# A change to a kernel

A Trainium2 kernel in Tile. Each change is traced through the code before it is run; then its result is given, and at the end why.

## The inputs

From the reference program:

~~~python
kernel_name = 'mk_hybrid_d4_jaxref_r8_8521d3'
~~~

The reference program's inputs, by name, type and shape:

~~~text
L0_attn_a_X: float32 [8, 512, 128]
L0_attn_a_Wq: float32 [128, 128]
L0_attn_a_Wv: float32 [128, 128]
L0_attn_a_q_norm_w: float32 [16, 8]
L0_attn_a_v_norm_w: float32 [16, 8]
L0_attn_b_Wq: float32 [128, 128]
L0_attn_b_Wk: float32 [128, 128]
L0_attn_b_Wv: float32 [128, 128]
L0_ffn_gate_w: float32 [8, 128]
L0_ffn_expert_bias: float32 [8]
L0_ffn_w_up: float32 [8, 512, 128]
L0_ffn_w_down: float32 [8, 128, 512]
L1_attn_a_Wqkv: float32 [128, 384]
L1_attn_a_bqkv: float32 [384]
L1_attn_a_Wout: float32 [128, 128]
L1_attn_a_bout: float32 [128]
L1_attn_b_Wk: float32 [128, 128]
L1_attn_b_Wq: float32 [128, 128]
L1_attn_b_Wv: float32 [128, 128]
L1_ffn_Wg: float32 [128, 8]
L1_ffn_bg: float32 [8]
L1_ffn_W1: float32 [8, 128, 512]
L1_ffn_b1: float32 [8, 512]
L1_ffn_W2: float32 [8, 512, 128]
L1_ffn_b2: float32 [8, 128]
L2_attn_a_Wq: float32 [128, 128]
L2_attn_a_bq: float32 [128]
L2_attn_a_Wk: float32 [128, 128]
L2_attn_a_bk: float32 [128]
L2_attn_a_Wv: float32 [128, 128]
L2_attn_a_bv: float32 [128]
L2_attn_a_Wo: float32 [128, 128]
L2_attn_a_bo: float32 [128]
L2_attn_b_w_qkv: float32 [128, 384]
L2_attn_b_w_proj: float32 [128, 128]
L2_attn_b_b_proj: float32 [128]
L2_attn_b_ln_gamma: float32 [128]
L2_attn_b_ln_beta: float32 [128]
L2_ffn_w_gate: float32 [352, 128]
L2_ffn_w_up: float32 [352, 128]
L2_ffn_w_down: float32 [128, 352]
L3_attn_a_qkv_w: float32 [384, 128]
L3_attn_a_qkv_b: float32 [384]
L3_attn_a_proj_w: float32 [128, 128]
L3_attn_a_proj_b: float32 [128]
L3_attn_b_w_norm_in: float32 [128]
L3_attn_b_w_norm_out: float32 [128]
L3_attn_b_router_w1: float32 [128, 64]
L3_attn_b_router_w2: float32 [64, 3]
L3_attn_b_router_b2: float32 [3]
L3_attn_b_ttt_w1: float32 [128, 32]
L3_attn_b_ttt_b1: float32 [32]
L3_attn_b_ttt_w2: float32 [32, 32]
L3_attn_b_ttt_b2: float32 [32]
L3_attn_b_lambdas: float32 [8]
L3_attn_b_slr_wq1: float32 [128, 32]
L3_attn_b_slr_wq2: float32 [128, 32]
L3_attn_b_slr_wk1: float32 [128, 32]
L3_attn_b_slr_wk2: float32 [128, 32]
L3_attn_b_slr_wv: float32 [128, 32]
L3_attn_b_slr_wo: float32 [32, 128]
L3_attn_b_slr_lam: float32 []
L3_attn_b_landmarks: float32 [64, 128]
L3_attn_b_mix_w: float32 [256, 128]
L3_attn_b_bus_compress: float32 [128, 128]
L3_attn_b_bus_expand: float32 [128, 128]
L3_attn_b_bus_publish: float32 [128, 128]
L3_ffn_w_gate: float32 [352, 128]
L3_ffn_w_up: float32 [352, 128]
L3_ffn_w_down: float32 [128, 352]
~~~

## The kernel

This version passes the check below. Parts that the changes do not touch are left out, as marked.

~~~python
from contextlib import ExitStack
import numpy as np
import concourse.bass as bass
import concourse.tile as tile
from concourse import mybir
from concourse.masks import make_identity
from concourse._compat import with_exitstack
F32 = mybir.dt.float32
BF16 = mybir.dt.bfloat16
I32 = mybir.dt.int32
AF = mybir.ActivationFunctionType
ALU = mybir.AluOpType
AX = mybir.AxisListType
P = 128
B, S, D, H, HD = 8, 512, 128, 16, 8
NT = S // P
EXPERTS, HID = 8, 512
FF = 352
CH = [(0, 128), (128, 128), (256, 96)]
NEG = -1e30
LN_EPS = 1e-5
C_MASK, C_LIN, C_BD, C_COS, C_SIN, C_ONE1, C_ONE8, C_RSEL, C_COSB, C_SINB, C_PRIO = (
    0, 512, 640, 768, 1280, 1792, 1793, 1794, 1798, 1862, 1926
)
N_CONST = C_PRIO + EXPERTS
def _constants():
    c = np.zeros((P, N_CONST), np.float32)
    p, f = np.arange(P)[:, None], np.arange(P)[None, :]
    c[:, C_MASK + 384 : C_MASK + 512] = np.where(f <= p, 0.0, NEG)
    c[:, C_LIN : C_LIN + P] = p <= f
    c[:, C_BD : C_BD + P] = p // HD == f // HD
    inv = (1.0 / np.float32(10000.0) ** (np.arange(0, HD, 2, dtype=np.float32) / HD)).astype(np.float32)
    ang = np.arange(S, dtype=np.float32)[:, None] * inv[None, :]
    cos = np.repeat(np.cos(ang), 2, axis=1).astype(np.float32)
    sin = np.repeat(np.sin(ang), 2, axis=1).astype(np.float32)
    sin[:, 0::2] *= -1.0
    c[:, C_COS : C_COS + S] = np.tile(cos.T, (H, 1))
    c[:, C_SIN : C_SIN + S] = np.tile(sin.T, (H, 1))
    c[:, C_ONE1] = np.arange(P) % 32 == 1
    c[:, C_ONE8] = np.arange(P) % 32 == 8
    for r in range(4):
        c[:, C_RSEL + r] = np.arange(P) % 32 // HD == r
    c[:, C_COSB : C_COSB + B * HD] = cos[:B].reshape(-1)
    c[:, C_SINB : C_SINB + B * HD] = sin[:B].reshape(-1)
    c[:, C_PRIO : C_PRIO + EXPERTS] = np.arange(EXPERTS, 0, -1)
    return c
def bc(ap, axis, n):
    ap = ap.unsqueeze(axis)
    shape = list(ap.shape)
    shape[axis] = n
    return ap.to_broadcast(shape)
class Net:
    def __init__(self, ctx, tc, a):
        self.tc, self.nc, self.a = tc, tc.nc, a
        nc = self.nc
        g = ctx.enter_context(tc.tile_pool(name="glob", bufs=1))
        self.g = g
        self.aw = ctx.enter_context(tc.tile_pool(name="aw", bufs=2))
        self.sm = ctx.enter_context(tc.tile_pool(name="small", bufs=3))
        psum = bass.MemoryType.PSUM
        self.p_sc = ctx.enter_context(tc.tile_pool(name="p_sc", bufs=2, space=psum))
        self.p_av = ctx.enter_context(tc.tile_pool(name="p_av", bufs=2, space=psum))
        self.p_m = ctx.enter_context(tc.tile_pool(name="p_m", bufs=2, space=psum))
        self.x = g.tile([P, B * NT, D], F32, name="x")
        self.xn = g.tile([P, B * NT, D], F32, name="xn")
        self.xT = g.tile([P, B * S], F32, name="xT")
        xd = a["X"].rearrange("b (t p) d -> p (b t) d", p=P)
        nc.sync.dma_start(self.xb(0), xd[:, 0:NT, :])
        self.c = g.tile([P, N_CONST], F32, name="consts")
        nc.scalar.dma_start(self.c, a["consts"])
        for b in range(1, B):
            nc.sync.dma_start(self.xb(b), xd[:, b * NT : (b + 1) * NT, :])
        self.ident = g.tile([P, P], F32, name="ident")
        make_identity(nc, self.ident)
        self.mhalf = g.tile([P, P], F32, name="mhalf")
        nc.gpsimd.memset(self.mhalf, -0.5)
        self.ones = g.tile([P, P], F32, name="ones")
        nc.gpsimd.memset(self.ones, 1.0)
        self.inv128 = g.tile([P, P], F32, name="inv128")
        nc.gpsimd.memset(self.inv128, 1.0 / P)
    def xb(self, b):
        return self.x[:, b * NT : (b + 1) * NT, :]
    def xnb(self, b):
        return self.xn[:, b * NT : (b + 1) * NT, :]
    def xTb(self, b):
        return self.xT[:, b * S : (b + 1) * S]
    def cc(self, at, n):
        return self.c[:, at : at + n]
    def sc(self):
        return self.p_sc.tile([P, 2, 512], F32, tag="sc", name="sc")
    def av(self):
        return self.p_av.tile([P, 512], F32, tag="av", name="av")
    def m(self):
        return self.p_m.tile([P, 512], F32, tag="m", name="m")
    def small(self, shape, tag):
        return self.sm.tile(shape, F32, tag=tag, name=tag)
    def weights(self, key):
        src = self.a[key]
        t = self.aw.tile([P, 1536], F32, tag="aw", name=key)
        self.nc.sync.dma_start(t[:, : src.shape[1]], src)
        return t
    def rows(self, key):
        src = self.a[key]
        t = self.aw.tile([P, 768], F32, tag="rows", name=key)
        self.nc.scalar.dma_start(t[:, : src.shape[1]], src.partition_broadcast(P))
        return t
    def add_x(self, b, what):
        self.nc.vector.tensor_tensor(self.xb(b), self.xb(b), what, ALU.add)
    def rsqrt(self, out, in_, eps, mul=None):
        nc = self.nc
        if mul is None:
            nc.gpsimd.tensor_scalar(out, in_, float(eps), None, ALU.add)
        else:
            nc.gpsimd.tensor_scalar(out, in_, float(mul), float(eps), ALU.mult, ALU.add)
        n = out.shape[-1]
        nc.gpsimd.tensor_tensor(out, out, self.mhalf[:, :n], ALU.pow)
    def stats(self, src, eps):
        nc = self.nc
        st = self.small([P, NT, 6], "bnst")
        mv = self.small([P, NT, 2], "bnmv")
        for t in range(NT):
            nc.vector.bn_stats(st[:, t, :], src[:, t, :])
            nc.vector.bn_aggr(mv[:, t, :], st[:, t, :])
        rs = self.small([P, NT], "rstd")
        self.rsqrt(rs, mv[:, :, 1], eps)
        return mv, rs
    def norm(self, out, src, eps=LN_EPS):
        mv, rs = self.stats(src, eps)
        for t in range(NT):
            self.nc.vector.tensor_scalar(
                out[:, t, :], src[:, t, :], mv[:, t, 0:1], rs[:, t : t + 1], ALU.subtract, ALU.mult
            )
    def transposed(self, out, src, act=False):
        nc = self.nc
        pt = self.m()
        for t in range(NT):
            nc.tensor.transpose(pt[:, t * P : (t + 1) * P], src[:, t, :], self.ident)
        if act:
            nc.scalar.copy(out, pt)
        else:
            nc.vector.tensor_copy(out, pt)
    def ln(self, b, transpose=True):
        self.norm(self.xnb(b), self.xb(b))
        if transpose:
            self.transposed(self.xTb(b), self.xnb(b))
    def project(self, pool, attn, w, tag):
        nc = self.nc
        aT = pool.tile([P, S], F32, tag="attnT", name=f"attnT{tag}")
        self.transposed(aT, attn, act=True)
        o = self.av()
        for t in range(NT):
            nc.tensor.matmul(
                o[:, t * P : (t + 1) * P], lhsT=aT[:, t * P : (t + 1) * P], rhs=w, start=True, stop=True
            )
        return o.rearrange("p (t d) -> p t d", t=NT)
    def linear_attention(self):
        nc = self.nc
        w = self.weights("l0a_w")
        nw = self.rows("l0a_rows")
        with self.tc.tile_pool(name="l0a", bufs=2) as pool:
            for b in range(B):
                self.ln(b)
                xT, xn = self.xTb(b), self.xnb(b)
                ps = self.sc()
                for t in range(NT):
                    nc.tensor.matmul(
                        ps[:, t // 2, (t % 2) * 256 : (t % 2) * 256 + 256],
                        lhsT=xT[:, t * P : (t + 1) * P],
                        rhs=w[:, 0:256],
# ... lines 170 to 172 left out
                flat = ps.rearrange("p a n -> p (a n)")
                sq = pool.tile([P, NT * 256], F32, tag="sq", name="sq")
                nc.scalar.activation(sq, flat, AF.Square)
                ss = pool.tile([P, P], F32, tag="ss", name="ss")
                nc.vector.tensor_reduce(ss, sq.rearrange("p (n d) -> p n d", d=HD), AX.X, ALU.add)
                rs = pool.tile([P, P], F32, tag="rs", name="rs")
                self.rsqrt(rs, ss, 1e-8, 1.0 / HD)
                qv = pool.tile([P, NT, 256], F32, tag="qv", name="qv")
                nc.vector.tensor_tensor(
                    qv.rearrange("p t (n d) -> p (t n) d", d=HD),
                    flat.rearrange("p (n d) -> p n d", d=HD),
                    bc(rs, 2, HD),
                    ALU.mult,
                )
                nc.vector.tensor_tensor(qv, qv, bc(nw[:, 0:256], 1, NT), ALU.mult)
                qT = pool.tile([P, S], F32, tag="qT", name="qT")
                self.transposed(qT, qv[:, :, 0:P], act=True)
                kT = pool.tile([P, 4, S], F32, tag="kT", name="kT")
                for r in range(4):
                    nc.vector.tensor_scalar(
                        kT[:, r, :], xT, self.cc(C_RSEL + r, 1), None, ALU.mult
                    )
                o = self.av()
                state = None
                for t in range(NT):
                    tok = slice(t * P, (t + 1) * P)
                    es = []
                    for half in range(2):
                        s = self.sc()
                        for jj in range(2):
                            rows = slice(32 * (2 * half + jj), 32 * (2 * half + jj) + 32)
                            for r in range(4):
                                nc.tensor.matmul(
                                    s[:, jj, r * P : (r + 1) * P],
                                    lhsT=kT[rows, r, tok],
                                    rhs=qT[rows, tok],
                                    start=True,
                                    stop=True,
                                )
                        e = pool.tile([P, 8, P], F32, tag="lin_e", name="lin_e", bufs=4)
                        nc.vector.tensor_tensor(
                            e,
                            s.rearrange("p j (r q) -> p (j r) q", r=4),
                            bc(self.cc(C_LIN, P), 1, 8),
                            ALU.mult,
                        )
                        es.append(e)
                    if state is not None:
                        nc.tensor.matmul(o[:, tok], lhsT=qT[:, tok], rhs=state, start=True, stop=False)
                    for h in range(H):
                        nc.tensor.matmul(
                            o[:, t * P + h * HD : t * P + (h + 1) * HD],
                            lhsT=es[h // 8][:, h % 8, :],
                            rhs=qv[:, t, P + h * HD : P + (h + 1) * HD],
                            start=state is None,
                            stop=state is None or h == H - 1,
                        )
                    if t < NT - 1:
                        kv = self.m()
                        nc.tensor.matmul(
                            kv[:, 0:P], lhsT=xn[:, t, :], rhs=qv[:, t, P:256], start=True, stop=True
                        )
                        new = pool.tile([P, P], F32, tag="state", name="state", bufs=4)
                        nc.vector.tensor_tensor(new, kv[:, 0:P], self.cc(C_BD, P), ALU.mult)
                        if state is not None:
                            nc.vector.tensor_tensor(new, new, state, ALU.add)
                        state = new
                self.add_x(b, o.rearrange("p (t d) -> p t d", t=NT))
    def moe_load(self, key):
        nc, a = self.nc, self.a
        n = EXPERTS * HID
        w1 = self.moe_pool.tile([P, n], F32, tag="w1", name=f"{key}_w1")
        w2 = self.moe_pool.tile([P, n], F32, tag="w2", name=f"{key}_w2")
        for q in range(4):
            cols = slice(q * n // 4, (q + 1) * n // 4)
            nc.gpsimd.dma_start(w1[:, cols], a[f"{key}_w1"][:, cols])
            nc.gpsimd.dma_start(w2[:, cols], a[f"{key}_w2"][:, cols])
        wide = a[f"{key}_small"].shape[1]
        s = self.moe_pool.tile([P, 48], F32, tag="wsmall", name=f"{key}_small")
        nc.gpsimd.dma_start(s[:, :wide], a[f"{key}_small"])
        r = self.moe_pool.tile([P, EXPERTS], F32, tag="wrow", name=f"{key}_row")
        nc.gpsimd.dma_start(r, a[f"{key}_row"].partition_broadcast(P))
        return w1, w2, s, r
    def first_max(self, w, tag):
        nc = self.nc
        mx = self.small([P, NT], f"mx{tag}")
        nc.vector.tensor_reduce(mx, w, AX.X, ALU.max)
        key = self.small([P, NT, EXPERTS], f"key{tag}")
        nc.vector.tensor_tensor(key, w, bc(mx, 2, EXPERTS), ALU.is_equal)
        nc.vector.tensor_tensor(key, key, bc(self.cc(C_PRIO, EXPERTS), 1, NT), ALU.mult)
        km = self.small([P, NT], f"km{tag}")
        nc.vector.tensor_reduce(km, key, AX.X, ALU.max)
        one = self.small([P, NT, EXPERTS], f"one{tag}")
        nc.vector.tensor_tensor(one, key, bc(km, 2, EXPERTS), ALU.is_equal)
        return mx, one
    def gates(self, pool, b, small, row, top2):
        nc = self.nc
        ps = self.m()
        pl = ps[:, 0 : NT * EXPERTS].rearrange("p (t e) -> p t e", t=NT)
        for t in range(NT):
            nc.tensor.matmul(
                pl[:, t, :],
                lhsT=self.xTb(b)[:, t * P : (t + 1) * P],
                rhs=small[:, 0:EXPERTS],
                start=True,
                stop=True,
            )
        w = self.small([P, NT, EXPERTS], "gate_w")
        nc.vector.tensor_tensor(w, pl, bc(row, 1, NT), ALU.add)
        if top2:
            mx = self.small([P, NT], "gate_mx")
            nc.vector.tensor_reduce(mx, w, AX.X, ALU.max)
            nc.vector.tensor_tensor(w, w, bc(mx, 2, EXPERTS), ALU.subtract)
            nc.scalar.activation(w, w, AF.Exp)
            sm = self.small([P, NT], "gate_sm")
            nc.vector.tensor_reduce(sm, w, AX.X, ALU.add)
            nc.vector.reciprocal(sm, sm)
            nc.vector.tensor_tensor(w, w, bc(sm, 2, EXPERTS), ALU.mult)
            m1, one1 = self.first_max(w, "a")
            rest = self.small([P, NT, EXPERTS], "gate_rest")
# ... lines 293 to 303 left out
        pt = self.m()
        for t in range(NT):
            nc.tensor.transpose(pt[0:EXPERTS, t * P : (t + 1) * P], w[:, t, :], self.ident)
        gT = pool.tile([EXPERTS, S], F32, tag="gT", name="gT")
        nc.vector.tensor_copy(gT, pt[0:EXPERTS, :])
        return gT
    def moe(self, ws, first):
        nc = self.nc
        w1, w2, small, row = ws
        with self.tc.tile_pool(name="moe", bufs=2) as pool:
            pick = pool.tile([EXPERTS, EXPERTS * P], F32, tag="pick", name="pick", bufs=1)
# ... lines 315 to 317 left out
            for b in range(B):
# ... lines 319 to 323 left out
                acc = pool.tile([P, S], F32, tag="acc", name="acc")
                for e in range(EXPERTS):
                    h = pool.tile([P, 4, S], F32, tag="h", name="h")
# ... lines 327 to 344 left out
                    gb = pool.tile([P, S], F32, tag="gb", name="gb")
# ... lines 346 to 352 left out
                    part = acc if e == 0 else pool.tile([P, S], F32, tag="part", name="part")
# ... lines 354 to 366 left out
                if first:
                    o = pool.tile([P, NT, D], F32, tag="o", name="o")
# ... lines 369 to 373 left out
    def max_pass(self, pool, qbf, kbf, qpad, causal):
        nc = self.nc
        nm = pool.tile([P, NT, 16], F32, tag="nm", name="nm")
        for g in range(4):
            for t in range(NT):
                n = (t + 1) * P if causal else S
                for half in range(2):
                    s = self.sc()
                    for jj in range(2):
# ... lines 383 to 391 left out
                        if causal:
                            junk = pool.tile([P, S], BF16, tag="junk", name="junk")
# ... lines 394 to 406 left out
        pt = self.m()
        for t in range(NT):
            nc.tensor.transpose(pt[0:16, t * P : (t + 1) * P], nm[:, t, :], self.ident)
        mT = pool.tile([16, S], F32, tag="mT", name="mT")
# ... lines 411 to 413 left out
    def exp_pass(self, pool, g, qpad, kpad, vaug, scale, causal, bufs=3):
        nc = self.nc
        acc = self.av()
        for t in range(NT):
            at = t * P if causal else 0
            n = S - at
            for half in range(2):
# ... lines 421 to 431 left out
                e = pool.tile([P, 2, S], F32, tag="e", name="e", bufs=bufs)
# ... lines 433 to 452 left out
        aT = pool.tile([P, S], F32, tag="avT", name="avT")
        nc.vector.tensor_copy(aT, acc)
        pt = self.m()
# ... lines 456 to 459 left out
    def one_over(self, o, eps=None):
        den = self.small([P, NT, 4], "den")
        if eps is None:
            self.nc.vector.reciprocal(den, o[:, :, :, 8])
        else:
            self.nc.vector.tensor_scalar(den, o[:, :, :, 8], eps, None, ALU.add)
            self.nc.vector.reciprocal(den, den)
        return den
    def mha(self, key, rope, biases, eps=None, post=None):
        nc, a = self.nc, self.a
        w = self.weights(f"{key}_w")
        rows = self.rows(f"{key}_rows")
        if biases:
            cols = self.aw.tile([P, 4], F32, tag="cols", name=f"{key}_cols")
            nc.scalar.dma_start(cols, a[f"{key}_cols"])
        with self.tc.tile_pool(name=f"{key}_fix", bufs=1) as fix, self.tc.tile_pool(
            name=f"{key}_p", bufs=2
        ) as pool:
            bufs = []
            for i in range(2):
                qpad = fix.tile([P, 4, S], F32, tag=f"qpad{i}", name=f"qpad{i}")
                kpad = fix.tile([P, 4, S], F32, tag=f"kpad{i}", name=f"kpad{i}")
                qbf = fix.tile([P, 4, S], BF16, tag=f"qbf{i}", name=f"qbf{i}")
                kbf = fix.tile([P, 4, S], BF16, tag=f"kbf{i}", name=f"kbf{i}")
                vaug = fix.tile([P, NT, H, 32], F32, tag=f"vaug{i}", name=f"vaug{i}")
# ... lines 485 to 491 left out
            def spread(dst, src, eng):
                for g in range(4):
                    eng.dma_start(dst[0:P:4, g, :], src[32 * g : 32 * g + 32, :])
            def prepare(b):
# ... lines 496 to 498 left out
                for which, pad, padbf in ((0, qpad, qbf), (1, kpad, kbf)):
                    nat = pool.tile([P, S], F32, tag="nat", name="nat")
# ... lines 501 to 503 left out
                    if rope:
                        pr = self.m()
                        nc.tensor.matmul(pr, lhsT=w[:, at + P : at + 2 * P], rhs=xT, start=True, stop=True)
                        rot = pool.tile([P, S], F32, tag="rot", name="rot")
# ... lines 508 to 516 left out
                    natbf = pool.tile([P, S], BF16, tag="natbf", name="natbf")
# ... lines 518 to 541 left out
            def attend(b):
                qpad, kpad, _, _, vaug = bufs[b % 2]
                attn = pool.tile([P, NT, D], F32, tag="attn", name="attn")
# ... lines 545 to 555 left out
                out = pool.tile([P, NT, D], F32, tag="attn", name="out")
# ... lines 557 to 565 left out
    def post_norm(self, pool, b, out, rows):
        nc = self.nc
        nc.gpsimd.tensor_tensor(out, out, self.xnb(b), ALU.add)
        y = pool.tile([P, NT, D], F32, tag="attnT", name="y")
        self.norm(y, out)
        nc.vector.tensor_tensor(y, y, bc(rows[:, 2 * P : 3 * P], 1, NT), ALU.mult)
        nc.vector.tensor_tensor(y, y, bc(rows[:, 3 * P : 4 * P], 1, NT), ALU.add)
        return y
    def block_attention(self):
        nc = self.nc
        w = self.weights("l0b_w").rearrange("p (a g c) -> p a g c", a=3, g=16)
        with self.tc.tile_pool(name="l0b", bufs=2) as pool:
            def prepare(b):
# ... lines 579 to 581 left out
                for which, tag in ((0, "qpad"), (1, "kpad"), (2, "vpad")):
                    pad = pool.tile([P, 4, S], F32, tag=tag, name=tag, bufs=1 if which == 2 else 2)
# ... lines 584 to 604 left out
                qbf = pool.tile([P, 4, S], BF16, tag="qbf", name="qbf", bufs=1)
                kbf = pool.tile([P, 4, S], BF16, tag="kbf", name="kbf", bufs=1)
                nc.gpsimd.tensor_copy(qbf, qpad)
                nc.gpsimd.tensor_copy(kbf, kpad)
                vaug = pool.tile([P, NT, H, 32], F32, tag="vaug", name="vaug")
# ... lines 610 to 619 left out
            def attend(b, qpad, kpad, vaug):
                on = pool.tile([P, 4, 4, NT, HD], F32, tag="on", name="on", bufs=1)
# ... lines 622 to 630 left out
                y = pool.tile([P, NT, D], F32, tag="y", name="y")
# ... lines 632 to 667 left out
    def batch_attention(self):
        nc = self.nc
        w = self.weights("l1a_w")
        rows = self.rows("l1a_rows")
        n = NT * D
        with self.tc.tile_pool(name="l1a", bufs=1) as fix, self.tc.tile_pool(name="l1a_p", bufs=2) as pool:
            qk = fix.tile([P, 2, B, n], F32, tag="qk", name="qk")
            v = fix.tile([P, B, n], F32, tag="v", name="v")
            sc = fix.tile([P, B, NT * H, B], F32, tag="scores", name="scores")
            nc.gpsimd.memset(sc, NEG)
            for b in range(B):
                self.ln(b)
                for t in range(NT):
# ... lines 681 to 691 left out
                    r1 = pool.tile([P, 32, HD], F32, tag="r1", name="r1")
                    r2 = pool.tile([P, 32, HD], F32, tag="r2", name="r2")
# ... lines 694 to 707 left out
            for k in range(B):
                for i in range(k, B, 4):
                    m = min(4, B - i)
                    prod = pool.tile([P, 4, n], F32, tag="prod", name="prod")
# ... lines 712 to 719 left out
            for i in range(0, B, 4):
                s = sc[:, i : i + 4].rearrange("p i h k -> p (i h) k")
                mx = pool.tile([P, 4 * NT * H], F32, tag="mx", name="mx")
# ... lines 723 to 728 left out
            for k in range(B):
                for i in range(k, B, 4):
# ... lines 731 to 736 left out
                    else:
                        prod = pool.tile([P, 4, n], F32, tag="prod", name="prod")
# ... lines 739 to 742 left out
            for b in range(B):
                o = self.project(pool, qk[:, 1, b].rearrange("p (t d) -> p t d", t=NT), w[:, 640:768], "l1a")
                out = pool.tile([P, NT, D], F32, tag="out", name="out")
                nc.vector.tensor_tensor(out, o, bc(rows[:, 640:768], 1, NT), ALU.add)
                self.add_x(b, out)
    def single_head(self):
        nc = self.nc
        w = self.weights("l1b_w")
        scale = D**-0.5
        with self.tc.tile_pool(name="l1b", bufs=2) as pool:
            for b in range(B):
                self.ln(b)
                xT = self.xTb(b)
                qT = pool.tile([P, S], F32, tag="qT", name="qT")
                kT = pool.tile([P, S], F32, tag="kT", name="kT")
                v = pool.tile([P, NT, D], F32, tag="v", name="v")
# ... lines 759 to 767 left out
                for t in range(NT):
# ... lines 769 to 773 left out
                    sm = pool.tile([P, S], F32, tag="sm", name="sm")
# ... lines 775 to 785 left out
                    eT = pool.tile([P, S], F32, tag="eT", name="eT")
# ... lines 787 to 794 left out
    def quantize(self, pool, t, n, rows=P):
# ... lines 796 to 800 left out
        def scratch(tag, w=wide):
            return pool.tile([P, w], F32, tag=tag, name=tag)
        sc = scratch("q_sc", wide // 16)[:rows, :nb]
        nc.vector.tensor_reduce(sc, blocks, AX.X, ALU.max, apply_absolute_value=True)
# ... lines 805 to 825 left out
    def fp4_weights(self, key):
        nc, a = self.nc, self.a
        gu = self.ffn_pool.tile([P, 2 * FF], F32, tag="fp4_gu", name=f"{key}_gu")
        dn = self.ffn_pool.tile([P, 3, P], F32, tag="fp4_dn", name=f"{key}_dn")
        with self.tc.tile_pool(name=f"{key}_raw", bufs=1) as pool:
            for k, name in enumerate(("gate", "up")):
                raw = pool.tile([P, 3, P], F32, tag=name, name=name)
# ... lines 833 to 841 left out
            raw = pool.tile([P, FF], F32, tag="down", name="down")
# ... lines 843 to 849 left out
    def fp4_ffn(self, ws):
        nc = self.nc
        gu, dn = ws
        with self.tc.tile_pool(name="fp4", bufs=2) as pool:
            def widen(b):
# ... lines 855 to 859 left out
                h = pool.tile([P, NT * FF], F32, tag="h", name="h")
                for t in range(NT):
# ... lines 862 to 870 left out
                    sg = pool.tile([P, FF], F32, tag="sg", name="sg")
# ... lines 872 to 875 left out
            def narrow(b, h):
                hT = pool.tile([P, 3, S], F32, tag="hT", name="hT")
# ... lines 878 to 898 left out
    def hybrid(self):
        nc, a = self.nc, self.a
        w = self.weights("l3b_w")
        rows = self.rows("l3b_rows")
# ... lines 903 to 907 left out
        with self.tc.tile_pool(name="l3b", bufs=1) as fix, self.tc.tile_pool(name="l3b_p", bufs=2) as pool:
            route = fix.tile([P, B], F32, tag="route", name="route")
            lamT = fix.tile([P, S], F32, tag="lamT", name="lamT")
            nc.vector.memset(lamT, 0.0)
            nc.vector.tensor_scalar(lamT, lamT, lam, None, ALU.add)
            keep = fix.tile([P, 1], F32, tag="keep", name="keep")
            nc.vector.tensor_scalar(keep, lam, -1.0, 1.0, ALU.mult, ALU.add)
            nlam = fix.tile([P, 1], F32, tag="nlam", name="nlam")
            nc.vector.tensor_scalar(nlam, rows[:, 259:260], -1.0, None, ALU.mult)
            last = fix.tile([P, B], F32, tag="last", name="last")
            def rms(src, out, wrow):
                ss = self.small([P, NT], "rms_ss")
                for t in range(NT):
                    junk = pool.tile([P, D], F32, tag="junk", name="junk")
                    nc.scalar.activation(junk, src[:, t, :], AF.Square, accum_out=ss[:, t : t + 1])
                rs = self.small([P, NT], "rms_rs")
                self.rsqrt(rs, ss, 1.1920929e-07, 1.0 / D)
                for t in range(NT):
                    nc.vector.scalar_tensor_tensor(
                        out[:, t, :], src[:, t, :], rs[:, t : t + 1], wrow, ALU.mult, ALU.mult
                    )
            for b in range(B):
                self.ln(b, transpose=False)
                xr = pool.tile([P, NT, D], F32, tag="xr", name="xr")
# ... lines 932 to 936 left out
            def softmax(s, p, n, scale):
                nm = self.small([P, 1], "sx_nm")
                nc.vector.tensor_reduce(nm[0:p], s, AX.X, ALU.max, negate=True)
                if scale != 1.0:
                    nc.vector.tensor_scalar(nm[0:p], nm[0:p], scale, None, ALU.mult)
                tot = self.small([P, 1], "sx_tot")
                out = pool.tile([P, 64], F32, tag="sx", name="sx")
                nc.scalar.activation(out[0:p, 0:n], s, AF.Exp, bias=nm[0:p], scale=scale, accum_out=tot[0:p])
                nc.vector.reciprocal(tot[0:p], tot[0:p])
                nc.vector.tensor_scalar(out[0:p, 0:n], out[0:p, 0:n], tot[0:p], None, ALU.mult)
                return out
            ps = self.m()
            nc.tensor.matmul(ps[0:64, 0:B], lhsT=r1, rhs=route, start=True, stop=True)
            hid = fix.tile([64, B], F32, tag="hid", name="hid")
# ... lines 951 to 953 left out
            lg = fix.tile([B, 3], F32, tag="lg", name="lg")
            nc.vector.tensor_tensor(lg, ps[0:B, 0:3], rows[0:B, 256:259], ALU.add)
            probs = softmax(lg, B, 3, 1.0)
            p12 = fix.tile([B, 1], F32, tag="p12", name="p12")
            nc.vector.tensor_tensor(p12, probs[0:B, 1:2], probs[0:B, 2:3], ALU.add)
            spread = fix.tile([B, 2, B], F32, tag="spread", name="spread")
# ... lines 960 to 969 left out
            gate = fix.tile([P, 2, B], F32, tag="gate", name="gate")
# ... lines 971 to 976 left out
            aT = fix.tile([64, B], F32, tag="aT", name="aT")
# ... lines 978 to 980 left out
            arc = fix.tile([P, B], F32, tag="arc", name="arc")
            nc.vector.tensor_tensor(arc, ps[:, 0:B], gate[:, 1, :], ALU.mult)
            scale = 32**-0.5
            for b in range(B):
                xT = self.xTb(b)
                qT = pool.tile([64, S], F32, tag="qT", name="qT")
                kT = pool.tile([64, S], F32, tag="kT", name="kT")
# ... lines 988 to 991 left out
                v = pool.tile([P, NT, 32], F32, tag="v", name="v")
# ... lines 993 to 1002 left out
                AT = pool.tile([P, NT, S], F32, tag="AT", name="AT")
                for t in range(NT):
# ... lines 1005 to 1013 left out
                    e = pool.tile([P, 2, S], F32, tag="e", name="e")
# ... lines 1015 to 1037 left out
                ctx = pool.tile([32, S], F32, tag="ctx", name="ctx")
# ... lines 1039 to 1041 left out
                u = pool.tile([P, S], F32, tag="u", name="u")
                nc.vector.tensor_scalar(u, xT, keep, None, ALU.mult)
                mixed = pool.tile([P, S], F32, tag="mixed", name="mixed")
# ... lines 1045 to 1056 left out
                o = pool.tile([P, NT, D], F32, tag="o", name="o")
# ... lines 1058 to 1074 left out
                wide = pool.tile([P, P], F32, tag="wide", name="wide")
# ... lines 1076 to 1080 left out
    def run(self, out, first=0, upto=16):
        moe_layers = [
            self.linear_attention,
            lambda: self.moe(self.experts, True),
            self.block_attention,
            lambda: self.moe(self.experts, True),
            self.batch_attention,
            lambda: self.moe(self.experts, False),
            self.single_head,
            lambda: self.moe(self.experts, False),
        ]
        layers = [
            lambda: self.mha("l2a", True, True, eps=1e-8),
            lambda: self.fp4_ffn(self.ffn),
            lambda: self.mha("l2b", False, False, post=self.post_norm),
            lambda: self.fp4_ffn(self.ffn),
            lambda: self.mha("l3a", True, True),
            lambda: self.fp4_ffn(self.ffn),
            self.hybrid,
            lambda: self.fp4_ffn(self.ffn),
        ]
        with self.tc.tile_pool(name="moe_w", bufs=1) as self.moe_pool:
            for n in range(first, min(upto, 8)):
                if n % 4 == 0 or n == first:
                    self.experts = self.moe_load(f"moe{n // 4}")
                moe_layers[n]()
        with self.tc.tile_pool(name="ffn_w", bufs=1) as self.ffn_pool:
            for n in range(max(first, 8), upto):
                if n % 4 == 0 or n == first:
                    self.ffn = self.fp4_weights(f"l{n // 4}f")
                layers[n - 8]()
        od = out.rearrange("b (t p) d -> p (b t) d", p=P)
        for b in range(B):
            self.nc.sync.dma_start(od[:, b * NT : (b + 1) * NT, :], self.xb(b))
@with_exitstack
def net_kernel(ctx: ExitStack, tc: tile.TileContext, a, out, first=0, upto=16):
    Net(ctx, tc, a).run(out, first, upto)
def _packed(i):
    f = {k: np.asarray(v) for k, v in i.items()}
    swap = np.arange(D) ^ 1
    def cat(*parts):
        return np.concatenate([np.asarray(p) for p in parts], axis=1)
    def row(*parts):
        return np.concatenate([np.asarray(p).reshape(-1) for p in parts])[None, :]
    def low(p):
        out = np.zeros((P, p.shape[1]), np.float32)
        out[: p.shape[0]] = p
        return out
    d = {"X": f["L0_attn_a_X"], "consts": _constants()}
    d["pick"] = np.repeat(np.eye(EXPERTS, dtype=np.float32), P, axis=1)
    d["l0a_w"] = cat(f["L0_attn_a_Wq"].T, f["L0_attn_a_Wv"].T)
    d["l0a_rows"] = row(f["L0_attn_a_q_norm_w"], f["L0_attn_a_v_norm_w"])
    pad = np.zeros((P, 3, 16, 32), np.float32)
    for k, name in enumerate(("Wq", "Wk", "Wv")):
        wt = f[f"L0_attn_b_{name}"].T.reshape(D, 16, 8)
        if k < 2:
            pad[:, k, :, 0:32:4] = wt
        else:
            pad[:, k, :, 0:8] = wt
    d["l0b_w"] = pad.reshape(P, -1)
    d["moe0_w1"] = f["L0_ffn_w_up"].transpose(2, 0, 1).reshape(P, -1)
    d["moe0_w2"] = f["L0_ffn_w_down"].reshape(EXPERTS, D, 4, P).transpose(3, 0, 2, 1).reshape(P, -1)
    d["moe0_small"] = f["L0_ffn_gate_w"].T
    d["moe0_row"] = row(f["L0_ffn_expert_bias"])
    d["moe1_w1"] = f["L1_ffn_W1"].transpose(1, 0, 2).reshape(P, -1)
    d["moe1_w2"] = f["L1_ffn_W2"].reshape(EXPERTS, 4, P, D).transpose(2, 0, 1, 3).reshape(P, -1)
    b1 = f["L1_ffn_b1"].reshape(EXPERTS, 4, P).transpose(2, 0, 1).reshape(P, -1)
    d["moe1_small"] = cat(f["L1_ffn_Wg"], b1, f["L1_ffn_b2"].T)
    d["moe1_row"] = row(f["L1_ffn_bg"])
    w, bq = f["L1_attn_a_Wqkv"], f["L1_attn_a_bqkv"]
    d["l1a_w"] = cat(w, w[:, 0:128][:, swap], w[:, 128:256][:, swap], f["L1_attn_a_Wout"])
    d["l1a_rows"] = row(bq, bq[0:128][swap], bq[128:256][swap], f["L1_attn_a_bout"])
    d["l1b_w"] = cat(f["L1_attn_b_Wq"], f["L1_attn_b_Wk"], f["L1_attn_b_Wv"])
    def rope_layer(key, wq, wk, wv, wo, bq, bk, bv, bo):
        d[f"{key}_w"] = cat(wq.T, wq.T[:, swap], wk.T, wk.T[:, swap], wv.T, wo.T)
        d[f"{key}_cols"] = np.stack([bq, bq[swap], bk, bk[swap]], axis=1)
        d[f"{key}_rows"] = row(bv, bo)
    rope_layer("l2a", *(f[f"L2_attn_a_{n}"] for n in ("Wq", "Wk", "Wv", "Wo", "bq", "bk", "bv", "bo")))
    w, bq = f["L3_attn_a_qkv_w"], f["L3_attn_a_qkv_b"]
# ... lines 1160 to 1164 left out
    b_proj = f["L2_attn_b_b_proj"]
    d["l2b_rows"] = row(np.zeros_like(b_proj), b_proj, f["L2_attn_b_ln_gamma"], f["L2_attn_b_ln_beta"])
    for key, name in (("l2f", "L2"), ("l3f", "L3")):
        for part in ("gate", "up", "down"):
            d[f"{key}_{part}"] = f[f"{name}_ffn_w_{part}"]
    h = {k[len("L3_attn_b_") :]: v for k, v in f.items() if k.startswith("L3_attn_b_")}
    d["l3b_w"] = cat(
        h["slr_wq1"], h["slr_wq2"], h["slr_wk1"], h["slr_wk2"], h["slr_wv"], h["router_w1"],
        h["mix_w"][:D], h["mix_w"][D:], h["bus_compress"], h["bus_publish"], h["bus_expand"],
        h["landmarks"].T, np.repeat(h["lambdas"], 16)[:, None],
        low(h["slr_wo"]), low(h["landmarks"]), low(h["router_w2"]),
    )
    d["l3b_rows"] = row(h["w_norm_in"], h["w_norm_out"], h["router_b2"], h["slr_lam"])
    return {k: np.ascontiguousarray(v) for k, v in d.items()}
def kernel(**inputs):
    import concourse.bacc as _bacc
    from concourse.bass_utils import run_bass_kernel_spmd as _run
    nc = _bacc.Bacc("TRN2", target_bir_lowering=False, num_devices=1)
    arrays, args = {}, {}
    for name, a in _packed(inputs).items():
        arrays[f"in_{name}"] = a
        args[name] = nc.dram_tensor(f"in_{name}", a.shape, mybir.dt.from_np(a.dtype), kind="ExternalInput").ap()
    out = nc.dram_tensor("out_0", (B, S, D), F32, kind="ExternalOutput").ap()
# ... lines 1188 to 1192 left out
~~~

## The check

Each version is built for the chip and then run in the instruction-level simulator with its race detector on. The run must end, and the outputs must be finite and agree with the reference within bounds. A version can fail by a data race, a semaphore race, a deadlock, NaN or inf, wrong values, a read of memory that it has not written, or a refusal by the build. The simulator fills memory that was never written with NaN and refuses most reads of bytes that still belong to an earlier tile. Tile gives a tile its slot at its first write; tiles of one tag take their slots in the order in which the code first writes them, while other ready work may be reordered; a deadlock over slots is found when the kernel is built.

## Change 1, to the kernel above

~~~diff
--- before.py
+++ after.py
@@ -156,88 +156,203 @@
     def linear_attention(self):
         nc = self.nc
         w = self.weights("l0a_w")
-        nw = self.rows("l0a_rows")
-        with self.tc.tile_pool(name="l0a", bufs=2) as pool:
-            for b in range(B):
-                self.ln(b)
-                xT, xn = self.xTb(b), self.xnb(b)
-                ps = self.sc()
-                for t in range(NT):
+        with self.tc.tile_pool(name="l0a", bufs=2) as pool, self.tc.tile_pool(
+            name="l0a_fix", bufs=1
+        ) as fix, self.tc.manual_schedule():
+            cols = fix.tile([P, 2], F32, tag="cols", name="l0a_cols")
+            nc.scalar.dma_start(cols, self.a["l0a_cols"])
+            pick = fix.tile([P, 4], F32, tag="pick", name="l0a_pick")
+            nc.vector.tensor_scalar(pick, self.cc(C_RSEL, 4), cols[:, 0:1], None, ALU.mult)
+            vms = []
+            for i in range(2):
+                vm = fix.tile([P, NT, 4, P], F32, tag=f"vm{i}", name=f"vm{i}")
+                nc.gpsimd.memset(vm, 0.0)
+                vms.append(vm)
+            def diagonal(vm, t):
+                v = vm[:, t].rearrange("p r c -> p (r c)")
+                return bass.AP(
+                    tensor=v.tensor, offset=v.offset, ap=[list(v.ap[0]), [136, 4], [32, 4], [1, HD]]
+                )
+            def begin_steps(b, box):
+                xT = self.xTb(b)
+                vm = vms[b % 2]
+                def project(half):
+                    ps = self.av()
+                    box["ps", half] = ps
+                    for k in range(2):
+                        t = 2 * half + k
+                        nc.tensor.matmul(
+                            ps[:, k * 256 : (k + 1) * 256],
+                            lhsT=xT[:, t * P : (t + 1) * P],
+                            rhs=w[:, 0:256],
+                            start=True,
+                            stop=True,
+                        )
+                    if half == 0:
+                        box["ss"] = pool.tile([P, P], F32, tag="ss", name="ss")
+                    sq = pool.tile([P, 512], F32, tag="sq", name="sq")
+                    nc.scalar.activation(sq, ps, AF.Square)
+                    nc.vector.tensor_reduce(
+                        box["ss"][:, half * 64 : (half + 1) * 64],
+                        sq.rearrange("p (n d) -> p n d", d=HD),
+                        AX.X,
+                        ALU.add,
+                    )
+                def scales():
+                    ss = box["ss"]
+                    nc.vector.tensor_scalar(ss, ss, 1.0 / HD, 1e-8, ALU.mult, ALU.add)
+                    r = pool.tile([P, P], F32, tag="r", name="r")
+                    nc.scalar.activation(r, ss, AF.Sqrt)
+                    r0 = pool.tile([P, P], F32, tag="r0", name="r0")
+                    nc.vector.reciprocal(r0, r)
+                    nc.vector.tensor_tensor(r, r0, r0, ALU.mult)
+                    nc.vector.scalar_tensor_tensor(r, r, -0.5, ss, ALU.mult, ALU.mult)
+                    nc.vector.scalar_tensor_tensor(r, r, 1.5, r0, ALU.add, ALU.mult)
+                    box["r"] = r.rearrange("p (t n) -> p t n", t=NT)
+                def normalise(half):
+                    ps = box["ps", half].rearrange("p (t n d) -> p t n d", t=2, d=HD)
+                    r = box["r"][:, 2 * half : 2 * half + 2, :]
+                    if half == 0:
+                        box["q"] = pool.tile([P, NT, P], F32, tag="q", name="q")
+                    nc.vector.tensor_tensor(
+                        box["q"][:, 2 * half : 2 * half + 2, :].rearrange("p t (n d) -> p t n d", d=HD),
+                        ps[:, :, 0:H, :],
+                        bc(r[:, :, 0:H], 3, HD),
+                        ALU.mult,
+                    )
+                    for k in range(2):
+                        nc.vector.tensor_tensor(
+                            diagonal(vm, 2 * half + k),
+                            ps[:, k, H:32, :].rearrange("p (j r) d -> p r j d", j=4),
+                            bc(r[:, k, H:32].rearrange("p (j r) -> p r j", j=4), 3, HD),
+                            ALU.mult,
+                        )
+                def queries():
+                    pt = self.m()
+                    for t in range(NT):
+                        nc.tensor.transpose(pt[:, t * P : (t + 1) * P], box["q"][:, t, :], self.ident)
+                    qm = pool.tile([P, NT, 4, P], F32, tag="qm", name="qm")
+                    box["qm"] = qm
+                    box["qT"] = pool.tile([P, S], F32, tag="qT", name="qT")
+                    v = pt.rearrange("p (t q) -> p t q", t=NT)
+                    for r in range(4):
+                        nc.scalar.activation(qm[:, :, r, :], v, AF.Copy, scale=pick[:, r : r + 1])
+                    nc.scalar.activation(box["qT"], pt, AF.Copy, scale=cols[:, 0:1])
+                return [
+                    lambda: self.norm(self.xnb(b), self.xb(b)),
+                    lambda: self.transposed(xT, self.xnb(b), act=True),
+                    lambda: project(0),
+                    lambda: project(1),
+                    scales,
+                    lambda: normalise(0),
+                    lambda: normalise(1),
+                    queries,
+                ]
+            def chunk_steps(b, box):
+                xT, xn, vm = self.xTb(b), self.xnb(b), vms[b % 2]
+                def scores(t):
+                    tok = slice(t * P, (t + 1) * P)
+                    ss = [self.sc() for _ in range(2)]
+                    for j in range(4):
+                        rows = slice(32 * j, 32 * j + 32)
+                        nc.tensor.matmul(
+                            ss[j // 2][:, j % 2, :],
+                            lhsT=xT[rows, tok],
+                            rhs=box["qm"][rows, t].rearrange("p r q -> p (r q)"),
+                            start=True,
+                            stop=True,
+                        )
+                    es = [pool.tile([P, 8, P], F32, tag=f"e{k}", name=f"e{k}") for k in range(2)]
+                    box["e", t] = es
+                    nc.vector.tensor_tensor(
+                        es[0], ss[0].rearrange("p j (r q) -> p (j r) q", r=4), bc(self.cc(C_LIN, P), 1, 8), ALU.mult
+                    )
+                    nc.scalar.copy(es[1], ss[1].rearrange("p j (r q) -> p (j r) q", r=4))
+                    nc.gpsimd.affine_select(
+                        out=es[1],
+                        in_=es[1],
+                        pattern=[[0, 8], [1, P]],
+                        compare_op=ALU.is_ge,
+                        fill=0.0,
+                        base=0,
+                        channel_multiplier=-1,
+                    )
+                def carry(t):
+                    kv = self.m()
                     nc.tensor.matmul(
-                        ps[:, t // 2, (t % 2) * 256 : (t % 2) * 256 + 256],
-                        lhsT=xT[:, t * P : (t + 1) * P],
-                        rhs=w[:, 0:256],
+                        kv[:, 0:P],
+                        lhsT=xn[:, t, :],
+                        rhs=diagonal(vm, t).rearrange("p r j d -> p j r d"),
                         start=True,
                         stop=True,
                     )
-                flat = ps.rearrange("p a n -> p (a n)")
-                sq = pool.tile([P, NT * 256], F32, tag="sq", name="sq")
-                nc.scalar.activation(sq, flat, AF.Square)
-                ss = pool.tile([P, P], F32, tag="ss", name="ss")
-                nc.vector.tensor_reduce(ss, sq.rearrange("p (n d) -> p n d", d=HD), AX.X, ALU.add)
-                rs = pool.tile([P, P], F32, tag="rs", name="rs")
-                self.rsqrt(rs, ss, 1e-8, 1.0 / HD)
-                qv = pool.tile([P, NT, 256], F32, tag="qv", name="qv")
-                nc.vector.tensor_tensor(
-                    qv.rearrange("p t (n d) -> p (t n) d", d=HD),
-                    flat.rearrange("p (n d) -> p n d", d=HD),
-                    bc(rs, 2, HD),
-                    ALU.mult,
-                )
-                nc.vector.tensor_tensor(qv, qv, bc(nw[:, 0:256], 1, NT), ALU.mult)
-                qT = pool.tile([P, S], F32, tag="qT", name="qT")
-                self.transposed(qT, qv[:, :, 0:P], act=True)
-                kT = pool.tile([P, 4, S], F32, tag="kT", name="kT")
-                for r in range(4):
-                    nc.vector.tensor_scalar(
-                        kT[:, r, :], xT, self.cc(C_RSEL + r, 1), None, ALU.mult
-                    )
-                o = self.av()
-                state = None
-                for t in range(NT):
+                    new = pool.tile([P, P], F32, tag="state", name="state", bufs=3)
+                    nc.vector.tensor_tensor(new, kv[:, 0:P], self.cc(C_BD, P), ALU.mult)
+                    if t:
+                        nc.gpsimd.tensor_tensor(new, new, box["state", t - 1], ALU.add)
+                    box["state", t] = new
+                def weigh(t):
                     tok = slice(t * P, (t + 1) * P)
-                    es = []
-                    for half in range(2):
-                        s = self.sc()
-                        for jj in range(2):
-                            rows = slice(32 * (2 * half + jj), 32 * (2 * half + jj) + 32)
-                            for r in range(4):
-                                nc.tensor.matmul(
-                                    s[:, jj, r * P : (r + 1) * P],
-                                    lhsT=kT[rows, r, tok],
-                                    rhs=qT[rows, tok],
-                                    start=True,
-                                    stop=True,
-                                )
-                        e = pool.tile([P, 8, P], F32, tag="lin_e", name="lin_e", bufs=4)
-                        nc.vector.tensor_tensor(
-                            e,
-                            s.rearrange("p j (r q) -> p (j r) q", r=4),
-                            bc(self.cc(C_LIN, P), 1, 8),
-                            ALU.mult,
-                        )
-                        es.append(e)
-                    if state is not None:
-                        nc.tensor.matmul(o[:, tok], lhsT=qT[:, tok], rhs=state, start=True, stop=False)
-                    for h in range(H):
+                    if t == 0:
+                        box["o"] = self.av()
+                    o = box["o"]
+                    if t:
                         nc.tensor.matmul(
-                            o[:, t * P + h * HD : t * P + (h + 1) * HD],
-                            lhsT=es[h // 8][:, h % 8, :],
-                            rhs=qv[:, t, P + h * HD : P + (h + 1) * HD],
-                            start=state is None,
-                            stop=state is None or h == H - 1,
-                        )
+                            o[:, tok],
+                            lhsT=box["state", t - 1],
+                            rhs=box["qT"][:, tok],
+                            start=True,
+                            stop=False,
+                            skip_group_check=True,
+                        )
+                    es = box.pop(("e", t))
+                    for r in range(4):
+                        for j in range(4):
+                            nc.tensor.matmul(
+                                o[32 * j : 32 * j + 32, tok],
+                                lhsT=vm[:, t, r, 32 * j : 32 * j + 32],
+                                rhs=es[j // 2][:, (j % 2) * 4 + r, :],
+                                start=t == 0 and r == 0,
+                                stop=r == 3,
+                                skip_group_check=True,
+                            )
+                def copy():
+                    box["oT"] = pool.tile([P, S], F32, tag="oT", name="oT")
+                    nc.scalar.activation(box["oT"], box["o"], AF.Copy, scale=cols[:, 1:2])
+                def finish():
+                    pt = self.m()
+                    for t in range(NT):
+                        tok = slice(t * P, (t + 1) * P)
+                        nc.tensor.transpose(pt[:, tok], box["oT"][:, tok], self.ident)
+                    self.add_x(b, pt.rearrange("p (t d) -> p t d", t=NT))
+                steps = [lambda: scores(0), lambda: carry(0)]
+                for t in range(1, NT):
+                    steps += [lambda t=t: scores(t), lambda t=t: weigh(t - 1)]
                     if t < NT - 1:
-                        kv = self.m()
-                        nc.tensor.matmul(
-                            kv[:, 0:P], lhsT=xn[:, t, :], rhs=qv[:, t, P:256], start=True, stop=True
-                        )
-                        new = pool.tile([P, P], F32, tag="state", name="state", bufs=4)
-                        nc.vector.tensor_tensor(new, kv[:, 0:P], self.cc(C_BD, P), ALU.mult)
-                        if state is not None:
-                            nc.vector.tensor_tensor(new, new, state, ALU.add)
-                        state = new
-                self.add_x(b, o.rearrange("p (t d) -> p t d", t=NT))
+                        steps.append(lambda t=t: carry(t))
+                return steps + [lambda: weigh(NT - 1), copy], finish
+            box = {}
+            for f in begin_steps(0, box):
+                f()
+            tail = None
+            for b in range(B):
+                main, finish = chunk_steps(b, box)
+                sides = []
+                if tail is not None:
+                    sides.append((0.2, [tail]))
+                if b + 1 < B:
+                    box = {}
+                    sides.append((1.0, begin_steps(b + 1, box)))
+                self.together(main, *sides)
+                tail = finish
+            tail()
+    @staticmethod
+    def together(main, *sides):
+        at = [((i + 1) / len(main), 0, f) for i, f in enumerate(main)]
+        for k, (share, side) in enumerate(sides):
+            at += [((i + 0.5) / len(side) * share, k + 1, f) for i, f in enumerate(side)]
+        for _, _, f in sorted(at, key=lambda x: x[:2]):
+            f()
     def moe_load(self, key):
         nc, a = self.nc, self.a
         n = EXPERTS * HID
@@ -1129,7 +1244,7 @@
     d = {"X": f["L0_attn_a_X"], "consts": _constants()}
     d["pick"] = np.repeat(np.eye(EXPERTS, dtype=np.float32), P, axis=1)
     d["l0a_w"] = cat(f["L0_attn_a_Wq"].T, f["L0_attn_a_Wv"].T)
-    d["l0a_rows"] = row(f["L0_attn_a_q_norm_w"], f["L0_attn_a_v_norm_w"])
+    d["l0a_cols"] = np.stack([f["L0_attn_a_q_norm_w"].reshape(-1), f["L0_attn_a_v_norm_w"].reshape(-1)], axis=1)
     pad = np.zeros((P, 3, 16, 32), np.float32)
     for k, name in enumerate(("Wq", "Wk", "Wv")):
         wt = f[f"L0_attn_b_{name}"].T.reshape(D, 16, 8)
~~~

### Trace

1. Hunks in order.
   - `linear_attention`: `nw = self.rows("l0a_rows")` goes away. New pool `l0a_fix` (bufs=1) holds `cols` [P,2], `pick` [P,4], `vm0` and `vm1` [P,4,4,128]. Everything after the load of `w` runs under `self.tc.manual_schedule()`.
   - `diagonal`: a hand-built AP with steps 136, 32, 1 over one 512-element part of `vm`.
   - `begin_steps`: norm, transpose, two projections into `self.av()`, scales, two normalisations, queries. Tags ss, sq, r, r0, q, qm, qT.
   - `chunk_steps`: scores in `self.sc()` (both slots), e0/e1, `carry` in `self.m()`, `weigh` into one `self.av()` tile `o`, `copy`, `finish`.
   - `together`: merges the step lists by fractional position.
   - `_packed`: `l0a_cols` replaces `l0a_rows`.

2. Inputs. `np.stack([... reshape(-1), ...], axis=1)`: the removed code read both weights as one 256-wide row, so each has 128 values and the array is [128,2]. `cols` takes it by `nc.scalar.dma_start(cols, self.a["l0a_cols"])`. The only printed user of `l0a_rows` was the removed line. `pick` reads four columns of `C_RSEL`, width 4 (1794..1797). Its writer is the constants DMA in `__init__`.

3. Does `diagonal` stay inside and hit the right columns? Index = 136r + 32j + d = 128r + (32j + 8r + d). Last: 408 + 96 + 7 = 511, inside 512. Column 32j+8r+d is head 4j+r. The source `ps[:, k, H:32, :]`, rearranged `(j r) d -> r j d`, supplies head 4j+r, and both shapes are [P,4,4,8]. Everything else in `vm` is zero from the memset and is never written. Dim 0 is copied from `v.ap[0]`, so partitions come from it alone.

4. Norm arithmetic. `ss` receives 64 columns per half, 32 groups per token tile. The view `(t n)` with t=4 has n=32, so it agrees. Mean square plus 1e-8, then Sqrt, then reciprocal r0. The next three operations give r0², then -0.5·ss·r0², then (that + 1.5)·r0. This is a Newton step for the inverse root, and each operand is written before it is read.

5. Scores. Before, the mask sat on xT; now it sits on q through `pick`. For j, rows 32j..32j+31, the product over the 8 rows with p%32//8 == r is the same sum. One matmul has N = 4·128 = 512 fp32, exactly a bank. The four row tiles go to `ss[0]` banks 0,1 and `ss[1]` banks 0,1, so no bank is shared by two row tiles. Legal.

6. Masks. `affine_select` has value q - p and keeps ≥ 0, which equals `c[:, C_LIN...] = p <= f`. The Pool instruction works on `es[1]` in SBUF, filled by a ScalarE copy from PSUM, so Pool does not touch PSUM.

7. Accumulation in `o`. At t=0, r=0, each j starts its own quadrant 32j and clears only that quadrant's bits. At r=1..3 it adds. At t=1 the state matmul with `start=True` covers all four quadrants and clears the bits of the whole bank. Chunk 0's columns are complete by then, and its data stays (the Trainium skill's PSUM page: bits are cleared, not data). The later matmuls at columns 128..255 find their bits set and add. Column tiles in one bank on different partitions are allowed. No fault here.

8. Orientation. `o` is now [dim, token]. `lhsT=state, rhs=qT` gives the sum over d of state[d,v]·qT[d,tok], the transpose of the old product. The v weight is applied per output row by `scale=cols[:, 1:2]`, and `finish` transposes back. The `carry` columns, reordered `p j r d`, come out as 32j+8r+d, plain head order, 128 elements. Values agree.

9. Merge order. `main` has 2+3+3+2+2 = 12 steps: s0, c0, s1, w0, c1, s2, w1, c2, s3, w2, w3, copy, at (i+1)/12. The side has 8 steps at (i+0.5)/8. Around the middle for b=0:
   - 0.250 s1
   - 0.3125 project(0) of batch 1
   - 0.333 w0
   - 0.417 c1
   - 0.4375 project(1) of batch 1
   - 0.500 s2
   - 0.5625 scales
   - 0.583 w1
   - 0.667 c2
   - 0.6875 normalise(0)
   - 0.750 s3
   - 0.8125 normalise(1)
   - 0.833 w2
   - 0.917 w3
   - 0.9375 queries
   - 1.0 copy.

10. How many `av` tiles live at once? The pool is `tile_pool(name="p_av", bufs=2, space=psum)`, and the change does not alter it. The opening `begin_steps(0)` uses two and both are read out by its normalisations. Then project(0) of batch 1 takes one slot and w0 takes the other for `o`. At 0.4375 `project(1)` asks for a third.
    - Its first candidate, `box["ps", 0]`, is last read by `normalise(0)`. That needs `box["r"]`, which comes from all of `ss`, whose columns 64..127 are written only from project(1)'s own tile. That slot cannot come free first.
    - The other candidate, `o`, is last read by `copy` at 1.0, after w1, w2 and w3, all written later in the code.

11. Can later work go ahead of project(1)? By data alone, w1..w3 and copy do not need it, so a scheduler that moves ready work could finish `o` first. But the block is entered with `self.tc.manual_schedule()`, whose name and the hand-made interleave of `together` point to the written order being kept. Then TensorE's project(1) matmul waits for `copy`, while the matmuls of w1..w3 sit behind it in the same queue. MATMULs start in program order there. That is a cycle.

12. Other tags in written order.
    - `m`: kv tiles, `transposed`, `queries` and `finish` are each read out at once, so two slots suffice.
    - `sc`: s(t) takes both, and both are read by the mask and copy in the same step.
    - `e0`/`e1`: e(2) takes its slot after w0 has read e(0).
    - `state`, bufs=3: state 0..2 of one batch, all read by w3 before the next c0.
    - `qm`, `qT`, `q`: two each, with batch b+1 in one and batch b in the other.
    - `vm`: batch b+1 writes `vms[(b+1) % 2]`, whose last readers were batch b-1's.
    
    All close.

13. PSUM space: 2·2 + 2 + 2 = 8 banks, all used, so no spare bank serves as a third `av` slot.

14. Weighing. Arithmetic, masks, flags and new names hold up. The one fault is the third live `av` tile at project(1) of batch 1: one slot waits on project(1) itself, the other on a `copy` written later. Under a kept program order it is certain and would be met while the kernel is built. Only a reordering inside `manual_schedule` would rescue it. The forecast is a deadlock over the `av` slots.

Verdict before the run: it deadlocks (chance of passing: 27 in 100).

### Result

The version deadlocked.

~~~text
DeadlockException: Deadlock detected!
Tile l2b_rows_23569 (needed by I-23570, InstDMACopy from kernel.py::105) is waiting for a slot of tag 'rows' of pool 'aw' (bufs=2); all of that tag's slots are held by l1a_rows_11977, l2a_rows_17561.
Tile l1a_w_11975 (needed by I-11976, InstDMACopy from kernel.py::100) is waiting for a slot of tag 'aw' of pool 'aw' (bufs=2); all of that tag's slots are held by l0a_w_114, l0b_w_3957.
Tile moe1_w1_11961 (needed by I-11963, InstDMACopy from kernel.py::363) is waiting for a slot of tag 'w1' of pool 'moe_w' (bufs=1); all of that tag's slots are held by moe0_w1_100.
Tile moe1_w2_11962 (needed by I-11964, InstDMACopy from kernel.py::364) is waiting for a slot of tag 'w2' of pool 'moe_w' (bufs=1); all of that tag's slots are held by moe0_w2_101.
Tile moe1_small_11971 (needed by I-11972, InstDMACopy from kernel.py::367) is waiting for a slot of tag 'wsmall' of pool 'moe_w' (bufs=1); all of that tag's slots are held by moe0_small_110.
Tile moe1_row_11973 (needed by I-11974, InstDMACopy from kernel.py::369) is waiting for a slot of tag 'wrow' of pool 'moe_w' (bufs=1); all of that tag's slots are held by moe0_row_112.
Tile av_273 (needed by I-274, InstMatmult from kernel.py::184) is waiting for a slot of tag 'av' (without tag= or offset=, a tile's tag is its name) of pool 'p_av' (bufs=2); all of that tag's slots are held by av_244, av_251.
If the tiles on a line above must be live at the same time, raise bufs= for their tag or give some of them another tag.
  line 1303, in kernel: with tile.TileContext(nc) as tc:
~~~

## Trying a fix

Step 10 found this fault. By the code's order, `av_244` is batch 1's first projection, `av_251` is `o`, and `av_273`, first written by I-274, is the second projection. The `rows`, `aw` and `moe_w` lines are later layers. Moving the second projection to `p_m` supplies its slot.

~~~diff
--- before.py
+++ after.py
@@ -178,5 +178,5 @@
                 vm = vms[b % 2]
                 def project(half):
-                    ps = self.av()
+                    ps = self.m() if half else self.av()
                     box["ps", half] = ps
                     for k in range(2):
~~~

`av` then holds one projection and `o`, which is its two slots. The second projection keeps one `m` slot from 0.4375 to 0.8125; only `carry(2)` needs `m` in between and takes the other, while `queries` comes after `normalise(1)`. Both tiles are one bank, so PSUM stays at 8 banks. The remaining risk is a value or race fault that the deadlock hid, though the accumulation flags and layouts trace correctly. Chance of passing: 87 in 100.

The patched version passed the check.

The run confirms that moving the second projection to `p_m` breaks the cycle over `av`, and that no value or race fault was hidden behind it; the patched version was not run on a chip. The patch cures the fault. The two batches stay interleaved. It gives up room in `m`: between `project(1)` and `normalise(1)` one slot is left, so `carry(2)` cannot overlap another `m` tile.

## Why change 1 failed

The rule comes from the check's own text and the message: a tile whose tag has no free slot waits, and tiles of one tag are first written in the order in which the code writes them. A cycle arises when each holder's last reader depends on the waiting tile or stands behind it.

Before the change, all four token tiles of a batch were projected into one `sc` tile, and `o` was a batch's one `av` tile, read by `add_x` before the next batch's code.

On a chip. The build stops while the instructions are being ordered, so no program exists and nothing reaches a chip.

The trace in hindsight. The forecast was right, and so was the cause. Step 10 decided it, on the merge order of step 9. The 12 main steps, the 8 side steps and the 8 PSUM banks hold on a recount.

Step 11 rested on a reading of the name `manual_schedule`, that the written order is kept. The deadlock agrees with it, though the message does not name that call.

The failing version was never simulated, so its result says nothing of the value and mask checks of steps 3 to 8. The patched version leaves that arithmetic as it was and passes with finite outputs that agree with the reference.

To carry over. When a change interleaves two batches by hand under a fixed order, list the live tiles of each tag, in PSUM and in SBUF, at every merged step. Compare the peak with `bufs`, and check whether each holder's last reader is written before the next request or depends on it.
